# Query-block loads and saves at the boundary between the projection phase and the attention phase: earlier issue, shared semaphores and relocated completion waits

A Trainium2 kernel in raw Bass, reviewed for correctness before it was run.

## The reference

~~~python
import numpy as np
import jax
import jax.numpy as jnp
def _softmax(x, axis=-1):
    return jax.nn.softmax(x, axis=axis)
def _gelu(x):
    return jax.nn.gelu(x, approximate=True)
def _silu(x):
    return jax.nn.silu(x)
def _sigmoid(x):
    return jax.nn.sigmoid(x)
def _layernorm(x, axis=-1, eps=1e-05):
    m = jnp.mean(x, axis=axis, keepdims=True)
    v = jnp.var(x, axis=axis, keepdims=True)
    return (x - m) / jnp.sqrt(v + eps)
def _scatter_add(tgt, idx, src, axis=0):
    return tgt.at[idx].add(src)
def _segment_sum(src, seg, n):
    return jax.ops.segment_sum(src, seg, n)
kernel_name = 'mk_prb_d1_jaxref_r8_5cb91b'
def setup_inputs(seed: int=0):
    np.random.seed(seed)
    _w = jnp.asarray
    def _L0_attn_setup():
        import jax, jax.numpy as jnp
        import numpy as np
        NUM_HEADS = 16
        key = jax.random.key(seed)
        ks = jax.random.split(key, 11)
        B, S, D = (4, 128, 128)
        M = 128
        hd = D // NUM_HEADS
        s = 0.02
        return {'x': jax.random.normal(ks[0], (B, S, D), jnp.float32), 'Wq': jax.random.normal(ks[1], (D, D), jnp.float32) * s, 'bq': jax.random.normal(ks[2], (D,), jnp.float32) * s, 'Wk': jax.random.normal(ks[3], (D, D), jnp.float32) * s, 'bk': jax.random.normal(ks[4], (D,), jnp.float32) * s, 'Wv': jax.random.normal(ks[5], (D, D), jnp.float32) * s, 'bv': jax.random.normal(ks[6], (D,), jnp.float32) * s, 'Wo': jax.random.normal(ks[7], (D, D), jnp.float32) * s, 'bo': jax.random.normal(ks[8], (D,), jnp.float32) * s, 'rel_k': jax.random.normal(ks[9], (2 * M + 1, hd), jnp.float32), 'rel_v': jax.random.normal(ks[10], (2 * M + 1, hd), jnp.float32)}
    _L0_attn_in = _L0_attn_setup()
    def _L0_ffn_setup():
        import jax, jax.numpy as jnp
        import numpy as np
        EPS = 1e-05
        def _quantize(W):
            gamma = jnp.mean(jnp.abs(W))
            return jnp.clip(jnp.round(W / (gamma + EPS)), -1.0, 1.0)
        key = jax.random.key(seed)
        k_x, k_w1, k_b1, k_w2, k_b2 = jax.random.split(key, 5)
        n_embd = 128
        d_ff = 4 * n_embd
        B, S = (4, 512)
        bound1 = 1.0 / np.sqrt(n_embd)
        bound2 = 1.0 / np.sqrt(d_ff)
        x = jax.random.normal(k_x, (B, S, n_embd), dtype=jnp.float32)
        W1 = jax.random.uniform(k_w1, (d_ff, n_embd), jnp.float32, -bound1, bound1)
        b1 = jax.random.uniform(k_b1, (d_ff,), jnp.float32, -bound1, bound1)
        W2 = jax.random.uniform(k_w2, (n_embd, d_ff), jnp.float32, -bound2, bound2)
        b2 = jax.random.uniform(k_b2, (n_embd,), jnp.float32, -bound2, bound2)
        return {'x': x, 'W1': W1, 'b1': b1, 'W2': W2, 'b2': b2}
    _L0_ffn_in = _L0_ffn_setup()
    _d = {'L0_attn_x': _L0_attn_in['x'], 'L0_attn_Wq': _L0_attn_in['Wq'], 'L0_attn_bq': _L0_attn_in['bq'], 'L0_attn_Wk': _L0_attn_in['Wk'], 'L0_attn_bk': _L0_attn_in['bk'], 'L0_attn_Wv': _L0_attn_in['Wv'], 'L0_attn_bv': _L0_attn_in['bv'], 'L0_attn_Wo': _L0_attn_in['Wo'], 'L0_attn_bo': _L0_attn_in['bo'], 'L0_attn_rel_k': _L0_attn_in['rel_k'], 'L0_attn_rel_v': _L0_attn_in['rel_v'], 'L0_ffn_W1': _L0_ffn_in['W1'], 'L0_ffn_b1': _L0_ffn_in['b1'], 'L0_ffn_W2': _L0_ffn_in['W2'], 'L0_ffn_b2': _L0_ffn_in['b2']}
    _x0 = _d['L0_attn_x']
    _d['L0_attn_x'] = jax.random.normal(jax.random.fold_in(jax.random.key(seed), 1), (16, 256, 128), dtype=_x0.dtype)
    del _x0
    return _d
def reference(L0_attn_x, L0_attn_Wq, L0_attn_bq, L0_attn_Wk, L0_attn_bk, L0_attn_Wv, L0_attn_bv, L0_attn_Wo, L0_attn_bo, L0_attn_rel_k, L0_attn_rel_v, L0_ffn_W1, L0_ffn_b1, L0_ffn_W2, L0_ffn_b2):
    def _L0_attn_ref(x, Wq, bq, Wk, bk, Wv, bv, Wo, bo, rel_k, rel_v):
        import jax, jax.numpy as jnp
        import numpy as np
        NUM_HEADS = 16
        B, S, D = x.shape
        H = NUM_HEADS
        hd = D // H
        M = (rel_k.shape[0] - 1) // 2
        def proj(W, b):
            return (x @ W.T + b).reshape(B, S, H, hd).transpose(0, 2, 1, 3)
        q = proj(Wq, bq)
        k = proj(Wk, bk)
        v = proj(Wv, bv)
        r = jnp.arange(S)
        idx = jnp.clip(r[None, :] - r[:, None], -M, M) + M
        rpk = rel_k[idx]
        rpv = rel_v[idx]
        content = jnp.einsum('bhqd,bhkd->bhqk', q, k)
        relative = jnp.einsum('bhqd,qkd->bhqk', q, rpk)
        scores = (content + relative) / jnp.sqrt(jnp.float32(hd))
        w = jax.nn.softmax(scores, axis=-1)
        out = jnp.einsum('bhqk,bhkd->bhqd', w, v) + jnp.einsum('bhqk,qkd->bhqd', w, rpv)
        out = out.transpose(0, 2, 1, 3).reshape(B, S, D)
        return out @ Wo.T + bo
    def _L0_ffn_ref(x, W1, b1, W2, b2):
        import jax, jax.numpy as jnp
        import numpy as np
        EPS = 1e-05
        def _quantize(W):
            gamma = jnp.mean(jnp.abs(W))
            return jnp.clip(jnp.round(W / (gamma + EPS)), -1.0, 1.0)
        Wq1 = _quantize(W1)
        Wq2 = _quantize(W2)
        h = jax.nn.relu(jnp.einsum('bsd,fd->bsf', x, Wq1) + b1)
        out = jnp.einsum('bsf,df->bsd', h, Wq2) + b2
        return out
    x = L0_attn_x
    xn = _layernorm(x, axis=-1)
    x = x + _L0_attn_ref(xn, L0_attn_Wq, L0_attn_bq, L0_attn_Wk, L0_attn_bk, L0_attn_Wv, L0_attn_bv, L0_attn_Wo, L0_attn_bo, L0_attn_rel_k, L0_attn_rel_v) + _L0_ffn_ref(xn, L0_ffn_W1, L0_ffn_b1, L0_ffn_W2, L0_ffn_b2)
    return x
_drawn_inputs = setup_inputs
def setup_inputs(seed=0):
    import zlib
    import numpy as np
    out = dict(_drawn_inputs(seed))
    spreads = {}
    factors = {'L0_attn_Wq': 8.0,
     'L0_attn_bq': 8.0,
     'L0_attn_Wk': 8.0,
     'L0_attn_bk': 200.0,
     'L0_attn_Wv': 21.439,
     'L0_attn_bv': 198.814,
     'L0_attn_Wo': 8.0,
     'L0_attn_bo': 200.0,
     'L0_attn_rel_k': 8.0,
     'L0_attn_rel_v': 8.0,
     'L0_ffn_b1': 8.0,
     'L0_ffn_b2': 200.0}
    for name, (base, spread) in spreads.items():
        noise = np.random.default_rng([zlib.crc32(name.encode()), seed]).standard_normal(out[name].shape)
        drawn = base * np.exp(spread * noise) if base else spread * noise
        out[name] = jnp.asarray(drawn.astype(out[name].dtype))
    for name, factor in factors.items():
        out[name] = (out[name] * factor).astype(out[name].dtype)
    return out
~~~

## The kernel before

This version passed the check below.

Parts that the change does not touch are left out, as marked.

~~~python
import math
from contextlib import ExitStack
import numpy as np
import concourse.bass as bass
from concourse import mybir
F32 = mybir.dt.float32
F16 = mybir.dt.float16
BF16 = mybir.dt.bfloat16
ALU = mybir.AluOpType
ACT = mybir.ActivationFunctionType
X_AXIS = mybir.AxisListType.X
B, S, D = 16, 256, 128
H = 16
HD = D // H
M = 128
NREL = 2 * M + 1
FF = 4 * D
P = 128
TOK = B * S
KH = S // P
FT = FF // P
G, HH = 4, 4
PARTS = 3
KR = PARTS * 32
QN = 32
NQB = S // QN
J, Q0 = 4, 8
BG = B // 8
UNITS = B
COLS = H * QN
CH = 4
NCH = TOK // (CH * P)
VD = HH * HD
VC = 2 * VD + 1
RC = 2 * HD + 1
QH = QN // 2
LO = COLS // 2
REL_PARTS = (4, 4, 4, 4, 5, 5, 6)
EW = 2 * S - 1 - 24
ESTART = EW - S
EWIN = S + Q0 - 1
PAD = S - 1 - M
NU = 2 * S - P
LN_EPS = 1e-5
Q_EPS = 1e-5
SCALE = 1.0 / math.sqrt(HD)
def wait(eng, sem, value):
    if isinstance(value, int) and value <= 0:
        return
    eng.wait_ge(sem, value)
def layer_kernel(nc, x, wqT, bq, wkT, bk, wvT, bv, woT, bo, rel_kT, rel_v, w1T, b1, w2T, b2, out):
    ctx = ExitStack()
    with ctx:
        def sb(name, shape, dt):
            return ctx.enter_context(nc.sbuf_tensor(name, shape, dt))
        def sem(name):
            return ctx.enter_context(nc.semaphore(name))
        q_dram = nc.dram_tensor("q_dram", (2, D, TOK), F16, kind="Internal").ap()
        relv_dram = nc.dram_tensor("relv_dram", (2 * S, HD), F32, kind="Internal").ap()
        y_dram = nc.dram_tensor("y_dram", (P, TOK // P, D), F32, kind="Internal").ap()
# ... lines 61 to 92 left out
        hid = carve([FT, CH * P])
        q_hi, q_lo = carve([TOK], F16), carve([TOK], F16)
        k_hi, k_lo = carve([TOK], F16), carve([TOK], F16)
        p32 = sb("p32", [P, 2, KH, COLS], F32)
# ... lines 97 to 99 left out
        eraw = p32_flat[0:KR, 2 * FF + CH * P:2 * FF + CH * P + EW]
        gvraw = attT[:, :, :].rearrange("p b s -> p (b s)")[:, 0:NU * HD].rearrange("p (u d) -> p u d", d=HD)
        wqkv = xr[:, 0, :, :].rearrange("p s d -> p (s d)")[:, 0:3 * D].rearrange("p (w n) -> p w n", w=3)
        bvb = xr[:, 0, :, :].rearrange("p s d -> p (s d)")[:, 3 * D:4 * D]
# ... lines 104 to 110 left out
        wthr = sb("wthr", [P, 4], F32)
        wneg = attT[:, :, :].rearrange("p b s -> p (b s)")[:, NU * HD:NU * HD + 2 * FF].rearrange("p (w n) -> p w n", w=2)
        vare = sb("vare", [P, 2, CH], F32)
        rstd = sb("rstd", [P, 2, CH], F32)
# ... lines 115 to 119 left out
        rden = sb("rden", [P, G], F32)
        rmask = sb("rmask", [P, G, HH], F32)
        obd = sb("obd", [P, 2, G, HH, HD], F32)
        obd_flat = obd[:, :, :, :, :].rearrange("p s g h d -> p (s g h d)")
        stats = obd_flat[:, 0:2 * CH * 6].rearrange("p (s t n) -> p s t n", s=2, t=CH)
        mv = obd_flat[:, 2 * CH * 6:2 * CH * 9].rearrange("p (s t n) -> p s t n", s=2, t=CH)
        obd2 = sb("obd2", [P, 2, 2, G, HH, HD], F16)
        rrden = sb("rrden", [P, QH], F32)
        rsum = sb("rsum", [P, QH, HD], F32)
        ps_s = ctx.enter_context(nc.psum_tensor("ps_s", [P, 2, KH, COLS], F32))
        ps_t = ctx.enter_context(nc.psum_tensor("ps_t", [P, 512], F32))
        ps_o = ctx.enter_context(nc.psum_tensor("ps_o", [P, 512], F32))
        ps_r = ctx.enter_context(nc.psum_tensor("ps_r", [P, 512], F32))
        ps_y = ctx.enter_context(nc.psum_tensor("ps_y", [P, 512], F32))
        q_out = [sem(f"q_out{i}") for i in range(BG)]
        build_first(nc, locals())
        build_main(nc, locals())
        build_last(nc, locals())
def build_first(nc, v):
    x, out = v["x"], v["out"]
    q_dram, relv_dram, y_dram = v["q_dram"], v["relv_dram"], v["y_dram"]
    v32 = v["v32"]
    x_sb, xn, xT, hid = v["x_sb"], v["xn"], v["xT"], v["hid"]
    q_hi, q_lo, k_hi, k_lo = v["q_hi"], v["q_lo"], v["k_hi"], v["k_lo"]
    kst, e4, v_sb, gv, gvraw, eraw = v["kst"], v["e4"], v["v_sb"], v["gv"], v["gvraw"], v["eraw"]
    wqkv, bvb, bobb, bo2b, onesf, bcol = v["wqkv"], v["bvb"], v["bobb"], v["bo2b"], v["onesf"], v["bcol"]
    wthr, wneg = v["wthr"], v["wneg"]
    w1_sb, wabs, wdiv, rcol = v["w1_sb"], v["wabs"], v["wdiv"], v["rcol"]
    stats, mv, vare, rstd, neghalf = v["stats"], v["mv"], v["vare"], v["rstd"], v["neghalf"]
    identf, identb, minus1, sel, hmask = v["identf"], v["identb"], v["minus1"], v["sel"], v["hmask"]
    ps_s, ps_t, ps_o, ps_r, ps_y = v["ps_s"], v["ps_t"], v["ps_o"], v["ps_r"], v["ps_y"]
    ps_f = ps_s[:, 1, 1, :]
    ctx = ExitStack()
    with ctx:
        def sem(name):
            return ctx.enter_context(nc.semaphore(name))
        w_in, ff_in, pad_in = sem("w_in"), sem("ff_in"), sem("pad_in")
        x_in = [sem(f"x_in{i}") for i in range(3)]
        relv_out, gv_in, pads_ready, e_in = sem("relv_out"), sem("gv_in"), sem("pads_ready"), sem("e_in")
        ones_ready, ident_ready, zero_ready = sem("ones_ready"), sem("ident_ready"), sem("zero_ready")
        dve_step, tab_ready = sem("dve_step"), sem("tab_ready")
        wabs_ready, gamma_ready, wq_ready = sem("wabs_ready"), sem("gamma_ready"), sem("wq_ready")
        var_ready, rstd_ready, xn_ready = sem("var_ready"), sem("rstd_ready"), sem("xn_ready")
        xnT_ready, xT_ready = sem("xnT_ready"), sem("xT_ready")
        q_ready, k_ready, v_ready = sem("q_ready"), sem("k_ready"), sem("v_ready")
        qhi_ready, khi_ready, qlo_ready, klo_ready = sem("qhi_ready"), sem("khi_ready"), sem("qlo_ready"), sem("klo_ready")
        v32_ready, v_copied, h_ready, hid_ready, f_ready, y_ready = sem("v32_ready"), sem("v_copied"), sem("h_ready"), sem("hid_ready"), sem("f_ready"), sem("y_ready")
        y_out = sem("y_out")
        kst_in = sem("kst_in")
        q_out = v["q_out"]
        block = ctx.enter_context(nc.Block())
        x_t = x.rearrange("b (h p) d -> p (b h) d", p=P)
        def loop(eng, body):
            body(0, False)
            with eng.Fori(1, NCH // 2 - 1) as i:
                body(i, False)
            body(NCH // 2 - 1, True)
        def tiles(i, p, n=CH):
            return bass.ds(i * (2 * n) + p * n, n)
        @block.sync
        def _(sp):
            half = TOK // P // 2
            sp.dma_start(x_sb[:, 0:CH, :], x_t[:, 0:CH, :]).then_inc(x_in[0], 16)
            sp.dma_start(wqkv[:, 0, :], v["wqT"]).then_inc(w_in, 16)
            sp.dma_start(wqkv[:, 1, :], v["wkT"]).then_inc(w_in, 16)
            sp.dma_start(wqkv[:, 2, :], v["wvT"]).then_inc(w_in, 16)
            sp.dma_start(bcol[:, 0:1], v["bq"].rearrange("(p o) -> p o", o=1)).then_inc(w_in, 16)
            sp.dma_start(bcol[:, 1:2], v["bk"].rearrange("(p o) -> p o", o=1)).then_inc(w_in, 16)
            with nc.allow_non_contiguous_dma(reason="512 bias values"):
                sp.dma_start(bcol[:, 2:2 + FT], v["b1"].rearrange("(t p) -> p t", p=P)).then_inc(w_in, 16)
            for t, src in ((bvb, "bv"), (bobb, "bo"), (bo2b, "b2")):
                sp.dma_start(t, v[src].rearrange("(o d) -> o d", o=1).to_broadcast([P, D])).then_inc(w_in, 16)
            sp.dma_start(x_sb[:, CH:half, :], x_t[:, CH:half, :]).then_inc(x_in[1], 16)
            sp.dma_start(x_sb[:, half:, :], x_t[:, half:, :]).then_inc(x_in[2], 16)
            sp.dma_start(relv_dram[0:PAD, :], v["rel_v"][0:1, :].to_broadcast([PAD, HD])).then_inc(relv_out, 16)
            sp.dma_start(relv_dram[PAD:PAD + NREL, :], v["rel_v"][:, :]).then_inc(relv_out, 16)
            sp.dma_start(relv_dram[PAD + NREL:2 * S, :],
                         v["rel_v"][NREL - 1:NREL, :].to_broadcast([2 * S - PAD - NREL, HD])).then_inc(relv_out, 16)
            sp.wait_ge(relv_out, 48)
            win = bass.AP(tensor=relv_dram.tensor, offset=0, ap=[[HD, P], [1, NU * HD]])
            sp.dma_start(gvraw.rearrange("p u d -> p (u d)"), win).then_inc(gv_in, 16)
            sp.wait_ge(pads_ready, 2)
            for s in range(PARTS):
                for j in range(J):
                    r0, c0 = 32 * s + HD * j, PAD - 24 + 8 * j
                    sp.dma_start(eraw[r0:r0 + HD, c0:c0 + NREL], v["rel_kT"]).then_inc(e_in, 16)
            def body(i, last):
                for p in range(2):
                    c = 2 * i + p
                    sp.wait_ge(klo_ready, c + 1)
                    for g in range(G):
                        for s, src in enumerate((k_hi, k_lo, k_hi)):
                            sp.dma_start(kst[32 * s:32 * s + 32, g, tiles(i, p, CH * P)],
                                         src[32 * g:32 * g + 32, tiles(i, p, CH * P)]).then_inc(kst_in, 16)
                    sp.wait_ge(y_ready, c + 1)
                    sp.dma_start(y_dram[:, tiles(i, p), :], x_sb[:, tiles(i, p), :]).then_inc(y_out, 16)
            loop(sp, body)
            sp.wait_ge(y_out, 16 * NCH)
            sp.wait_ge(kst_in, 16 * PARTS * G * NCH)
        @block.scalar
        def _(act):
            act.dma_start(w1_sb[:, 0, :], v["w1T"]).then_inc(ff_in, 16)
            act.dma_start(w1_sb[:, 1, :].rearrange("p (t n) -> p t n", t=FT),
                          v["w2T"].rearrange("(t p) n -> p t n", p=P)).then_inc(ff_in, 16)
            with nc.allow_non_contiguous_dma(reason="end rows of rel_k"):
                for end in range(2):
                    src = bass.AP(tensor=v["rel_kT"].tensor, offset=end * (NREL - 1), ap=[[0, KR // HD], [NREL, HD], [1, 1]])
                    act.dma_start(rcol[:, end:end + 1], src).then_inc(pad_in, 16)
            def copy_xT(c, p):
                wait(act, xnT_ready, c + 1)
                wait(act, f_ready, c - 1)
                nc.scalar.activation(xT[:, p, :], ps_t[:, :], ACT.Copy).then_inc(xT_ready, 1)
            copy_xT(0, 0)
            act.wait_ge(w_in, 144)
            def body(i, last):
                for p in range(2):
                    c = 2 * i + p
                    act.wait_ge(q_ready, c + 1)
                    for b in range(2):
                        dst = q_hi.rearrange("p (m b q) -> p m b q", m=NQB * J, b=B)[:, :, bass.ds(4 * i + 2 * p + b, 1), :]
                        ins = nc.scalar.activation(dst[:, :, 0, :], ps_o[:, S * b:S * b + S].rearrange("p (m q) -> p m q", q=Q0),
                                                   ACT.Identity, bias=bcol[:, 0:1])
                    ins.then_inc(qhi_ready, 1)
                    act.wait_ge(k_ready, c + 1)
                    nc.scalar.activation(k_hi[:, tiles(i, p, CH * P)], ps_r[:, :], ACT.Identity,
                                         bias=bcol[:, 1:2]).then_inc(khi_ready, 1)
                    for f in range(FT):
                        act.wait_ge(h_ready, c * FT + f + 1)
                        wait(act, f_ready, c)
                        nc.scalar.activation(hid[:, f, :], ps_s[:, 0, f % 2, :], ACT.Relu,
                                             bias=bcol[:, 2 + f:3 + f]).then_inc(hid_ready, 1)
                    if not (last and p == 1):
                        copy_xT(c + 1, 1 - p)
            loop(act, body)
        @block.gpsimd
        def _(pool):
            nc.gpsimd.memset(identf[:, :], 0.0).then_inc(zero_ready, 1)
            nc.gpsimd.memset(onesf, 1.0).then_inc(ones_ready, 1)
            nc.gpsimd.memset(neghalf[:, :], -0.5).then_inc(ones_ready, 1)
            pool.wait_ge(zero_ready, 1)
            nc.gpsimd.affine_select(out=identf[:, :], in_=identf[:, :], compare_op=ALU.not_equal, fill=1.0, base=0,
                                    pattern=[[-1, P]], channel_multiplier=1).then_inc(ident_ready, 1)
            pool.wait_ge(ones_ready, 2)
            def inverse_deviation(c, p):
                pool.wait_ge(var_ready, c + 1)
                nc.gpsimd.tensor_tensor(rstd[:, p, :], vare[:, p, :], neghalf[:, :], ALU.pow).then_inc(rstd_ready, 1)
            inverse_deviation(0, 0)
            nc.gpsimd.memset(v["qbd"][:, :, :, :, :], 0.0)
            nc.gpsimd.memset(v["qrel"][:, :, :, :, :], 0.0)
            def body(i, last):
                for p in range(2):
                    if not (last and p == 1):
                        inverse_deviation(2 * i + p + 1, 1 - p)
            loop(pool, body)
            for bg in range(BG):
                pool.wait_ge(qlo_ready, NCH // 2 * (bg + 1))
                for s, src in enumerate((q_hi, q_lo)):
                    pool.dma_start(q_dram[s].rearrange("p (a m c) -> a p m c", a=BG, m=NQB * J)[bg],
                                   src.rearrange("p (m a c) -> p m a c", a=BG, m=NQB * J)[:, :, bg, :]).then_inc(q_out[bg], 16)
        @block.vector
        def _(dve):
            done = [0]
            def step(ins):
                done[0] = done[0] + 1
                ins.then_inc(dve_step, 1)
                dve.wait_ge(dve_step, done[0])
            def norm(i, p, c):
                for t in range(CH):
                    last = nc.vector.bn_stats(stats[:, p, t, :], x_sb[:, bass.ds(i * 2 * CH + p * CH + t, 1), :][:, 0, :])
                step(last)
                st, m = stats[:, p, :, :], mv[:, p, :, :]
                nc.vector.tensor_tensor(m[:, :, 0], st[:, :, 1], st[:, :, 4], ALU.add)
# ... lines 292 to 300 left out
                for t in range(CH):
                    last = nc.vector.tensor_scalar(xn[:, p, t, :], x_sb[:, bass.ds(i * 2 * CH + p * CH + t, 1), :][:, 0, :],
                                                   mv[:, p, t, 0:1], rstd[:, p, t:t + 1], ALU.subtract, ALU.mult)
                last.then_inc(xn_ready, 1)
            dve.wait_ge(x_in[0], 16)
            norm(0, 0, 0)
# ... lines 307 to 309 left out
            for w in range(2):
                last = nc.vector.tensor_reduce(wabs[:, w:w + 1], w1_sb[:, w, :], X_AXIS, ALU.add,
                                               apply_absolute_value=True)
            last.then_inc(wabs_ready, 1)
            dve.wait_ge(gamma_ready, 1)
            step(nc.vector.tensor_scalar(wdiv[:, :], ps_f[:, 0:2], 1.0 / (FF * D), Q_EPS, ALU.mult, ALU.add))
# ... lines 316 to 337 left out
            start = done[0]
            def body(i, last):
                done[0] = start + i * 6
                for p in range(2):
# ... lines 342 to 345 left out
                    for b in range(2):
                        lo, hi = (t.rearrange("p (m b q) -> p m b q", m=NQB * J, b=B)[:, :, bass.ds(4 * i + 2 * p + b, 1), :][:, :, 0, :]
                                  for t in (q_lo, q_hi))
                        ins = nc.vector.scalar_tensor_tensor(
                            out=lo, in0=ps_o[:, S * b:S * b + S].rearrange("p (m q) -> p m q", q=Q0),
                            scalar=bcol[:, 0:1], in1=hi, op0=ALU.add, op1=ALU.subtract)
                    ins.then_inc(qlo_ready, 1)
                    dve.wait_ge(khi_ready, c + 1)
                    nc.vector.scalar_tensor_tensor(
# ... lines 355 to 373 left out
            dve.wait_ge(x_in[2], 16)
            dve.wait_ge(e_in, 16 * PARTS * J)
            nc.vector.tensor_copy(e4[:, :], eraw[:, :]).then_inc(tab_ready, 1)
            dve.wait_ge(gv_in, 16)
            nc.vector.tensor_copy(gv[:, :, 0:HD], gvraw).then_inc(tab_ready, 1)
            dve.wait_ge(tab_ready, 2)
            nc.vector.tensor_tensor(e4[32:64, :], eraw[32:64, :], e4[32:64, :], ALU.subtract)
            nc.vector.tensor_tensor(gv[:, :, HD + 1:RC], gvraw, gv[:, :, 0:HD], ALU.subtract)
# ... lines 382 to 385 left out
        def _(pe):
# ... lines 387 to 397 left out
            pe.wait_ge(w_in, 144)
            def body(i, last):
                for p in range(2):
                    c = 2 * i + p
                    pe.wait_ge(xT_ready, c + 1)
                    wait(pe, qlo_ready, c)
                    nc.tensor.matmul(ps_o[:, :], wqkv[:, 0, :], xT[:, p, :], start=True, stop=True).then_inc(q_ready, 1)
                    wait(pe, klo_ready, c)
# ... lines 406 to 410 left out
                    ins.then_inc(v_ready, 1)
                    if isinstance(i, int) and c == 0:
                        pe.wait_ge(wq_ready, 1)
                    for f in range(FT):
                        wait(pe, hid_ready, c * FT + f - 1)
                        nc.tensor.matmul(ps_s[:, 0, f % 2, :], w1_sb[:, 0, P * f:P * f + P], xT[:, p, :],
                                         start=True, stop=True).then_inc(h_ready, 1)
                    if not (last and p == 1):
                        transpose(c + 1, 1 - p)
                    pe.wait_ge(hid_ready, (c + 1) * FT)
# ... lines 421 to 429 left out
def build_main(nc, v):
    q_dram, q_out = v["q_dram"], v["q_out"]
    kst, e4, qbd, qrel, v_sb, gv, probs = v["kst"], v["e4"], v["qbd"], v["qrel"], v["v_sb"], v["gv"], v["probs"]
    s0, p32, rsum = v["s0"], v["p32"], v["rsum"]
    attT, xr, mx, mcol, mdiag = v["attT"], v["xr"], v["mx"], v["mcol"], v["mdiag"]
    obd2, gwin, ewin = v["obd2"], v["gwin"], v["ewin"]
    rden, rmask, obd, rrden, hmask, sel = v["rden"], v["rmask"], v["obd"], v["rrden"], v["hmask"], v["sel"]
    identb, minus1 = v["identb"], v["minus1"]
    ps_s, ps_o, ps_r, ps_y = v["ps_s"], v["ps_o"], v["ps_r"], v["ps_y"]
    ps_tb = v["ps_t"][:, 0:COLS // 2].bitcast(BF16).rearrange("p (g n) -> p g n", g=G)
    o_ps = ps_o[:, 0:G * (VD + 1)].rearrange("p (g e) -> p g e", g=G)
    r_ps = ps_r[:, 0:QH * RC].rearrange("p (q e) -> p q e", e=RC)
    y_ps = ps_y[:, 0:8 * QN].rearrange("p (b q) -> p b q", b=8)
    NDMA = 2 * PARTS * 4
    ctx = ExitStack()
    with ctx:
        def sem(name):
            return ctx.enter_context(nc.semaphore(name))
        q_in = [sem(f"q_in{i}") for i in range(2)]
        half_ready, half_copied = sem("half_ready"), sem("half_copied")
        scores_ready, max_ready, maxT_ready = sem("scores_ready"), sem("max_ready"), sem("maxT_ready")
        mcol_ready, mdiag_ready = sem("mcol_ready"), sem("mdiag_ready")
        shifted0, shifted, exp0_ready, hi0_ready = sem("shifted0"), sem("shifted"), sem("exp0_ready"), sem("hi0_ready")
        hi_ready, lo_ready, pool_lo_ready = sem("hi_ready"), sem("lo_ready"), sem("pool_lo_ready")
        rsum_ready, gwin_ready, ewin_ready = sem("rsum_ready"), sem("gwin_ready"), sem("ewin_ready")
        obd_hi_ready, obd_lo_ready = sem("obd_hi_ready"), sem("obd_lo_ready")
        exp_ready, pv_ready, rden_ready, rmask_ready, obd_ready = sem("exp_ready"), sem("pv_ready"), sem("rden_ready"), sem("rmask_ready"), sem("obd_ready")
        oT_ready, oT_copied = sem("oT_ready"), sem("oT_copied")
        rel_ready, rrden_ready, rel_copied = sem("rel_ready"), sem("rrden_ready"), sem("rel_copied")
        block = ctx.enter_context(nc.Block())
        def loop(eng, body):
            body(0, False)
            with eng.Fori(1, NQB - 1) as qb:
                body(qb, False)
            body(NQB - 1, True)
        def unit(qb, k):
            if k < 0 and isinstance(qb, int) and qb == 0:
                return None
            return (qb - 1, k + UNITS) if k < 0 else (qb, k)
        q_src = q_dram.rearrange("s (h d) (a n c) -> s a h d n c", d=HD, a=BG, n=NQB)
        @block.sync
        def _(sp):
            def body(qb, last):
                for bg in range(BG):
                    su = qb * BG + bg
                    if isinstance(qb, int) and qb == 0:
                        sp.wait_ge(q_out[bg], 32)
                    wait(sp, scores_ready, 8 * (su - 1))
                    for s in range(PARTS):
                        part = 1 if s == 2 else 0
                        for k in range(4):
                            src = q_src[part, bg].rearrange("(g k) d n c -> k d g n c", k=HH)[k, :, :, bass.ds(qb, 1), :]
                            sp.dma_start(qbd[32 * s + HD * k:32 * s + HD * k + HD, bg, :, k, :],
                                         src[:, :, 0, :]).then_inc(q_in[bg], 16)
                            src = q_src[part, bg].rearrange("h d n c -> d h n c")[:, :, bass.ds(qb, 1), 64 * k:64 * k + 64]
                            sp.dma_start(qrel[32 * s + HD * k:32 * s + HD * k + HD, bg, :, k, :],
                                         src[:, :, 0, :]).then_inc(q_in[bg], 16)
            loop(sp, body)
        @block.tensor
        def _(pe):
            def scores(qb, k):
                if k % 8 == 0:
                    pe.wait_ge(q_in[k // 8], (qb + 1) * (16 * NDMA))
                if k == 0:
                    pe.wait_ge(ewin_ready, qb + 1)
                for kh in range(KH):
                    wait(pe, (exp0_ready, exp_ready)[kh], UNITS * qb + k - 1)
                    bank = ps_s[:, k % 2, kh, :]
                    for g in range(G):
                        rhs = qbd[:, k // 8, g, :, :].rearrange("p h (j b q) -> p (h j) b q", j=J, b=8)[:, :, k % 8, :]
                        nc.tensor.matmul(bank[:, P * g:P * g + P], kst[:, g, S * k + P * kh:S * k + P * kh + P], rhs,
                                         start=(g == 0), stop=False, skip_group_check=True)
                    for q in range(Q0):
                        rhs = qrel[:, k // 8, :, :, :].rearrange("p h j (b q) -> p (h j) b q", b=8)[:, :, k % 8, q]
                        lhsT = ewin[:, P * kh + Q0 - 1 - q:P * kh + Q0 - 1 - q + P]
                        ins = nc.tensor.matmul(bank.rearrange("p (m q) -> p m q", q=Q0)[:, :, q], lhsT, rhs,
                                               start=False, stop=(q == Q0 - 1), skip_group_check=True)
                    ins.then_inc((half_ready, scores_ready)[kh], 1)
            def pv(qb, k):
# ... lines 509 to 513 left out
                for g in range(G):
                    for kh in range(KH):
                        hi, lo = (probs[:, k // 8, x, kh, k % 8, P * g:P * g + P] for x in range(2))
                        val = v_sb[:, KH * k + kh, g, :]
                        nc.tensor.matmul(o_ps[:, g, :], hi, val[:, 0:VD + 1], start=(g == 0 and kh == 0), stop=False,
                                         skip_group_check=True)
                        nc.tensor.matmul(o_ps[:, g, 0:VD], hi, val[:, VD + 1:VC], start=False, stop=False,
                                         skip_group_check=True)
                        ins = nc.tensor.matmul(o_ps[:, g, :], lo, val[:, 0:VD + 1], start=False,
                                               stop=(g == G - 1 and kh == KH - 1), skip_group_check=True)
                ins.then_inc(pv_ready, 1)
            def transposed(qb, k):
                pe.wait_ge(obd_lo_ready, UNITS * qb + k + 1)
                if k % 8 == 0:
                    wait(pe, oT_copied, BG * qb + k // 8)
                for x in range(2):
                    ins = nc.tensor.matmul(y_ps[:, k % 8, :], obd2[:, k % 2, x, :, :, :].rearrange("p g h d -> p (g h d)"), sel[:, :],
                                           start=(x == 0), stop=(x == 1))
                ins.then_inc(oT_ready, 1)
            def relative(qb, bg, part):
                first, last = sum(REL_PARTS[:part]), sum(REL_PARTS[:part + 1])
                if first % QH == 0:
                    wait(pe, rsum_ready, 2 * (BG * qb + bg) + first // QH)
                if first == 0 and bg == 0:
                    pe.wait_ge(gwin_ready, qb + 1)
                for q in range(first, last):
                    for kh in range(KH):
                        hi, lo = (probs[:, bg, x, kh, :, :].rearrange("p b (h q) -> p (b h) q", q=QN)[:, :, q] for x in range(2))
                        win = gwin[:, kh, QN - 1 - q, :]
                        nc.tensor.matmul(r_ps[:, q % QH, :], hi, win, start=(q % QH == 0 and kh == 0), stop=False,
                                         skip_group_check=True)
                        ins = nc.tensor.matmul(r_ps[:, q % QH, 0:HD + 1], lo, win[:, 0:HD + 1], start=False,
                                               stop=(q % QH == QH - 1 and kh == KH - 1), skip_group_check=True)
                if last % QH == 0:
                    ins.then_inc(rel_ready, 1)
            def relative_step(qb, k):
                for bg in range(BG):
                    for back in range(2):
                        part = k + UNITS * back - (10 + 8 * bg)
                        if 0 <= part < len(REL_PARTS) and not (back and isinstance(qb, int) and qb == 0):
                            relative(qb - back, bg, part)
            def body(qb, last):
                for k in range(UNITS):
                    n = UNITS * qb + k
# ... lines 558 to 564 left out
                    if k < UNITS - 1:
                        scores(qb, k + 1)
                    elif not last:
                        scores(qb + 1, 0)
                    pe.wait_ge(mdiag_ready, n + 1)
                    for kh in range(KH):
                        ins = nc.tensor.matmul(ps_s[:, k % 2, kh, :], minus1[:, :], mdiag[:, :, :].rearrange("p g n -> p (g n)"),
                                               start=False, stop=True, skip_group_check=True)
                        ins.then_inc((shifted0, shifted)[kh], 1)
                    if unit(qb, k - 4):
                        transposed(*unit(qb, k - 4))
                    relative_step(qb, k)
            scores(0, 0)
            loop(pe, body)
            transposed(NQB - 1, UNITS - 4)
            for k in (UNITS - 3, UNITS - 2, UNITS - 1):
                pv(NQB - 1, k)
                transposed(NQB - 1, k)
            relative(NQB - 1, 0, len(REL_PARTS) - 1)
            for part in range(len(REL_PARTS)):
                relative(NQB - 1, 1, part)
        @block.scalar
        def _(act):
            def copy_oT(qb, bg):
                act.wait_ge(oT_ready, 8 * (BG * qb + bg + 1))
                nc.scalar.activation(attT[:, 8 * bg:8 * bg + 8, bass.ds(qb * QN, QN)], y_ps[:, :, :],
                                     ACT.Copy).then_inc(oT_copied, 1)
            def copy_half(qb, k):
# ... lines 593 to 604 left out
            def high_part(qb, k):
                n = UNITS * qb + k
                act.wait_ge(exp0_ready, n + 1)
                if k % 8 == 0:
                    wait(act, rel_ready, 2 * (BG * qb + k // 8 - 1))
                nc.scalar.activation(probs[:, k // 8, 0, 0, k % 8, :], p32[:, k % 2, 0, :], ACT.Copy).then_inc(hi0_ready, 1)
                act.wait_ge(exp_ready, n + 1)
                nc.scalar.activation(probs[:, k // 8, 0, 1, k % 8, :], p32[:, k % 2, 1, :], ACT.Copy).then_inc(hi_ready, 1)
            def high_outputs(qb, k):
# ... lines 614 to 616 left out
                nc.scalar.activation(obd2[:, k % 2, 0, :, :, :], obd[:, k % 2, :, :, :], ACT.Copy).then_inc(obd_hi_ready, 1)
            def body(qb, last):
                for k in range(UNITS):
                    if unit(qb, k - 1):
# ... lines 621 to 623 left out
                    if k == 12:
                        copy_oT(qb, 0)
                    if k == 4 and unit(qb, -1):
                        copy_oT(qb - 1, 1)
                    if k < UNITS - 1:
                        copy_half(qb, k + 1)
                    elif not last:
                        copy_half(qb + 1, 0)
                    if unit(qb, k - 1):
                        high_part(*unit(qb, k - 1))
                    if k == UNITS - 2 and not last:
                        act.wait_ge(scores_ready, UNITS * (qb + 1))
                        rel_k_window(qb + 1)
                    if k == 9:
                        if unit(qb, -1):
                            act.wait_ge(rel_ready, 4 * qb)
                        for kh in range(KH):
                            win = gv[:, bass.ds(qb * -QN + (P * kh + S - QN), QN), :]
                            ins = nc.scalar.activation(gwin[:, kh, :, :], win, ACT.Copy)
                        ins.then_inc(gwin_ready, 1)
            def rel_k_window(qb):
                nc.scalar.activation(ewin[:, :], e4[:, bass.ds(qb * -QN + (ESTART - Q0 + 1), EWIN)], ACT.Copy).then_inc(ewin_ready, 1)
            rel_k_window(0)
            copy_half(0, 0)
            act.wait_ge(q_out[1], 32)
            loop(act, body)
            exponentials(NQB - 1, UNITS - 1)
            high_part(NQB - 1, UNITS - 1)
            for k in range(UNITS - 4, UNITS):
                high_outputs(NQB - 1, k)
            copy_oT(NQB - 1, 1)
        def low_part(engine, k, kh, c0, c1):
            return engine.tensor_tensor(probs[:, k // 8, 1, kh, k % 8, c0:c1], p32[:, k % 2, kh, c0:c1],
                                        probs[:, k // 8, 0, kh, k % 8, c0:c1], ALU.subtract)
        @block.gpsimd
        def _(pool):
            def low_outputs(qb, k):
                pool.wait_ge(obd_hi_ready, UNITS * qb + k + 1)
                nc.gpsimd.tensor_tensor(obd2[:, k % 2, 1, :, :, :], obd[:, k % 2, :, :, :], obd2[:, k % 2, 0, :, :, :],
                                        ALU.subtract).then_inc(obd_lo_ready, 1)
            def low_parts(qb, k):
                pool.wait_ge(hi0_ready, UNITS * qb + k + 1)
                low_part(nc.gpsimd, k, 0, LO, COLS)
                pool.wait_ge(hi_ready, UNITS * qb + k + 1)
                low_part(nc.gpsimd, k, 1, 0, COLS).then_inc(pool_lo_ready, 1)
            def body(qb, last):
                for k in range(UNITS):
                    if unit(qb, k - 4):
                        low_outputs(*unit(qb, k - 4))
                    if unit(qb, k - 1):
                        low_parts(*unit(qb, k - 1))
            loop(pool, body)
            low_parts(NQB - 1, UNITS - 1)
            for k in range(UNITS - 4, UNITS):
                low_outputs(NQB - 1, k)
        @block.vector
        def _(dve):
# ... lines 681 to 691 left out
            def denominators_by_head(qb, k):
                dve.wait_ge(rden_ready, UNITS * qb + k + 1)
                nc.vector.tensor_tensor(rmask[:, :, :], rden[:, :].rearrange("p (g o) -> p g o", o=1).to_broadcast([P, G, HH]),
                                        hmask[:, :].rearrange("p (o h) -> p o h", o=1).to_broadcast([P, G, HH]),
                                        ALU.mult).then_inc(rmask_ready, 1)
# ... lines 697 to 703 left out
            def sum_relative(qb, bg, half):
                done = 2 * (BG * qb + bg) + half + 1
                dve.wait_ge(rel_ready, done)
                dve.wait_ge(rel_copied, done - 1)
                nc.vector.reciprocal(rrden[:, :], r_ps[:, :, HD]).then_inc(rrden_ready, 1)
                pairs = bass.AP(tensor=r_ps.tensor, offset=r_ps.offset,
                                ap=[list(r_ps.ap[0]), [RC, QH], [1, HD], [HD + 1, 2]])
# ... lines 711 to 718 left out
            def relative_of(qb, k):
                for bg in range(BG):
                    for half in range(2):
                        at = 14 + 8 * bg + 3 * half
                        if k == at % UNITS and (at < UNITS or unit(qb, -1)):
                            return qb - at // UNITS, bg, half
            def body(qb, last):
                for k in range(UNITS):
                    n = UNITS * qb + k
# ... lines 728 to 761 left out
def build_last(nc, v):
    xr, attT, identf, big, y_dram, out = v["xr"], v["attT"], v["identf"], v["big"], v["y_dram"], v["out"]
    ps_s, ps_t, ps_o, ps_r, ps_y = v["ps_s"], v["ps_t"], v["ps_o"], v["ps_r"], v["ps_y"]
    NT = TOK // P
# ... lines 766 to 773 left out
    with ctx:
        def sem(name):
            return ctx.enter_context(nc.semaphore(name))
# ... lines 777 to 779 left out
        PARTS_ = [(bg, qh) for bg in range(BG) for qh in range(KH)]
# ... lines 781 to 783 left out
        def _(sp):
            sp.dma_start(wo_sb, v["woT"]).then_inc(wo_in, 16)
            sp.dma_start(y_sb, y_dram[:, :, :]).then_inc(y_in, 16)
            for m, (bg, qh) in enumerate(PARTS_):
                sp.wait_ge(y_ready, 2 * (m + 1))
                sp.dma_start(out_t[qh, :, 8 * bg:8 * bg + 8, :], y_v[:, qh, 8 * bg:8 * bg + 8, :]).then_inc(y_out, 16)
            sp.wait_ge(y_out, 16 * len(PARTS_))
        @block.tensor
        def _(pe):
# ... lines 793 to 839 left out
def kernel(**inputs):
# ... lines 841 to 848 left out
    for name, short in names.items():
# ... lines 850 to 852 left out
        args[short] = nc.dram_tensor(f"in_{short}", a.shape, mybir.dt.from_np(a.dtype), kind="ExternalInput").ap()
    out = nc.dram_tensor("out", (B, S, D), F32, kind="ExternalOutput").ap()
# ... lines 855 to 858 left out
~~~

## The change

The change hides the latency between the projection phase and the attention phase. The `bg == 0` half of the first query block's `qbd` and `qrel` loads is issued during the projection phase, from the sync and scalar queues. The second half of the queries is saved from the sync queue, so it no longer queues behind the first half on gpsimd. The waits for the `kst` copies and for the FFN output store move from the end of the first block to the engines that need them in the attention phase, so `q_in`, `kst_in` and `y_out` become kernel-wide semaphores.

~~~diff
--- before.py
+++ after.py
@@ -131,11 +131,22 @@
         ps_o = ctx.enter_context(nc.psum_tensor("ps_o", [P, 512], F32))
         ps_r = ctx.enter_context(nc.psum_tensor("ps_r", [P, 512], F32))
         ps_y = ctx.enter_context(nc.psum_tensor("ps_y", [P, 512], F32))
         q_out = [sem(f"q_out{i}") for i in range(BG)]
+        q_in = [sem(f"q_in{i}") for i in range(BG)]
+        kst_in, y_out = sem("kst_in"), sem("y_out")
         build_first(nc, locals())
         build_main(nc, locals())
         build_last(nc, locals())
+QB0_LOADS = [(s, k) for s in range(PARTS) for k in range(4)]
+def load_qbd(eng, v, qb, bg, s, k):
+    src = v["q_dram"].rearrange("s (h d) (a n c) -> s a h d n c", d=HD, a=BG, n=NQB)[1 if s == 2 else 0, bg]
+    src = src.rearrange("(g k) d n c -> k d g n c", k=HH)[k, :, :, bass.ds(qb, 1), :]
+    eng.dma_start(v["qbd"][32 * s + HD * k:32 * s + HD * k + HD, bg, :, k, :], src[:, :, 0, :]).then_inc(v["q_in"][bg], 16)
+def load_qrel(eng, v, qb, bg, s, k):
+    src = v["q_dram"].rearrange("s (h d) (a n c) -> s a h d n c", d=HD, a=BG, n=NQB)[1 if s == 2 else 0, bg]
+    src = src.rearrange("h d n c -> d h n c")[:, :, bass.ds(qb, 1), 64 * k:64 * k + 64]
+    eng.dma_start(v["qrel"][32 * s + HD * k:32 * s + HD * k + HD, bg, :, k, :], src[:, :, 0, :]).then_inc(v["q_in"][bg], 16)
 def build_first(nc, v):
     x, out = v["x"], v["out"]
     q_dram, relv_dram, y_dram = v["q_dram"], v["relv_dram"], v["y_dram"]
     v32 = v["v32"]
@@ -156,18 +167,16 @@
         w_in, ff_in, pad_in = sem("w_in"), sem("ff_in"), sem("pad_in")
         x_in = [sem(f"x_in{i}") for i in range(3)]
         relv_out, gv_in, pads_ready, e_in = sem("relv_out"), sem("gv_in"), sem("pads_ready"), sem("e_in")
         ones_ready, ident_ready, zero_ready = sem("ones_ready"), sem("ident_ready"), sem("zero_ready")
-        dve_step, tab_ready = sem("dve_step"), sem("tab_ready")
+        dve_step, tab_ready, zero_q = sem("dve_step"), sem("tab_ready"), sem("zero_q")
         wabs_ready, gamma_ready, wq_ready = sem("wabs_ready"), sem("gamma_ready"), sem("wq_ready")
         var_ready, rstd_ready, xn_ready = sem("var_ready"), sem("rstd_ready"), sem("xn_ready")
         xnT_ready, xT_ready = sem("xnT_ready"), sem("xT_ready")
         q_ready, k_ready, v_ready = sem("q_ready"), sem("k_ready"), sem("v_ready")
         qhi_ready, khi_ready, qlo_ready, klo_ready = sem("qhi_ready"), sem("khi_ready"), sem("qlo_ready"), sem("klo_ready")
         v32_ready, v_copied, h_ready, hid_ready, f_ready, y_ready = sem("v32_ready"), sem("v_copied"), sem("h_ready"), sem("hid_ready"), sem("f_ready"), sem("y_ready")
-        y_out = sem("y_out")
-        kst_in = sem("kst_in")
-        q_out = v["q_out"]
+        q_out, kst_in, y_out = v["q_out"], v["kst_in"], v["y_out"]
         block = ctx.enter_context(nc.Block())
         x_t = x.rearrange("b (h p) d -> p (b h) d", p=P)
         def loop(eng, body):
             body(0, False)
@@ -175,8 +184,13 @@
                 body(i, False)
             body(NCH // 2 - 1, True)
         def tiles(i, p, n=CH):
             return bass.ds(i * (2 * n) + p * n, n)
+        def save_queries(eng, bg):
+            eng.wait_ge(qlo_ready, NCH // 2 * (bg + 1))
+            for s, src in enumerate((q_hi, q_lo)):
+                eng.dma_start(q_dram[s].rearrange("p (a m c) -> a p m c", a=BG, m=NQB * J)[bg],
+                              src.rearrange("p (m a c) -> p m a c", a=BG, m=NQB * J)[:, :, bg, :]).then_inc(q_out[bg], 16)
         @block.sync
         def _(sp):
             half = TOK // P // 2
             sp.dma_start(x_sb[:, 0:CH, :], x_t[:, 0:CH, :]).then_inc(x_in[0], 16)
@@ -205,18 +219,24 @@
                     sp.dma_start(eraw[r0:r0 + HD, c0:c0 + NREL], v["rel_kT"]).then_inc(e_in, 16)
             def body(i, last):
                 for p in range(2):
                     c = 2 * i + p
+                    if last and p == 1:
+                        sp.wait_ge(q_out[0], 32)
+                        sp.wait_ge(zero_q, 2)
+                        for s, k in QB0_LOADS[:8]:
+                            load_qbd(sp, v, 0, 0, s, k)
+                        save_queries(sp, 1)
                     sp.wait_ge(klo_ready, c + 1)
                     for g in range(G):
                         for s, src in enumerate((k_hi, k_lo, k_hi)):
                             sp.dma_start(kst[32 * s:32 * s + 32, g, tiles(i, p, CH * P)],
                                          src[32 * g:32 * g + 32, tiles(i, p, CH * P)]).then_inc(kst_in, 16)
                     sp.wait_ge(y_ready, c + 1)
                     sp.dma_start(y_dram[:, tiles(i, p), :], x_sb[:, tiles(i, p), :]).then_inc(y_out, 16)
             loop(sp, body)
-            sp.wait_ge(y_out, 16 * NCH)
-            sp.wait_ge(kst_in, 16 * PARTS * G * NCH)
+            for s, k in QB0_LOADS[8:]:
+                load_qbd(sp, v, 0, 0, s, k)
         @block.scalar
         def _(act):
             act.dma_start(w1_sb[:, 0, :], v["w1T"]).then_inc(ff_in, 16)
             act.dma_start(w1_sb[:, 1, :].rearrange("p (t n) -> p t n", t=FT),
@@ -250,8 +270,12 @@
                                              bias=bcol[:, 2 + f:3 + f]).then_inc(hid_ready, 1)
                     if not (last and p == 1):
                         copy_xT(c + 1, 1 - p)
             loop(act, body)
+            act.wait_ge(q_out[0], 32)
+            act.wait_ge(zero_q, 2)
+            for s, k in QB0_LOADS:
+                load_qrel(act, v, 0, 0, s, k)
         @block.gpsimd
         def _(pool):
             nc.gpsimd.memset(identf[:, :], 0.0).then_inc(zero_ready, 1)
             nc.gpsimd.memset(onesf, 1.0).then_inc(ones_ready, 1)
@@ -263,20 +287,17 @@
             def inverse_deviation(c, p):
                 pool.wait_ge(var_ready, c + 1)
                 nc.gpsimd.tensor_tensor(rstd[:, p, :], vare[:, p, :], neghalf[:, :], ALU.pow).then_inc(rstd_ready, 1)
             inverse_deviation(0, 0)
-            nc.gpsimd.memset(v["qbd"][:, :, :, :, :], 0.0)
-            nc.gpsimd.memset(v["qrel"][:, :, :, :, :], 0.0)
+            nc.gpsimd.memset(v["qbd"][:, :, :, :, :], 0.0).then_inc(zero_q, 1)
             def body(i, last):
                 for p in range(2):
                     if not (last and p == 1):
                         inverse_deviation(2 * i + p + 1, 1 - p)
+                    if isinstance(i, int) and i + p == 0:
+                        nc.gpsimd.memset(v["qrel"][:, :, :, :, :], 0.0).then_inc(zero_q, 1)
             loop(pool, body)
-            for bg in range(BG):
-                pool.wait_ge(qlo_ready, NCH // 2 * (bg + 1))
-                for s, src in enumerate((q_hi, q_lo)):
-                    pool.dma_start(q_dram[s].rearrange("p (a m c) -> a p m c", a=BG, m=NQB * J)[bg],
-                                   src.rearrange("p (m a c) -> p m a c", a=BG, m=NQB * J)[:, :, bg, :]).then_inc(q_out[bg], 16)
+            save_queries(pool, 0)
         @block.vector
         def _(dve):
             done = [0]
             def step(ins):
@@ -444,9 +465,9 @@
     ctx = ExitStack()
     with ctx:
         def sem(name):
             return ctx.enter_context(nc.semaphore(name))
-        q_in = [sem(f"q_in{i}") for i in range(2)]
+        q_in = v["q_in"]
         half_ready, half_copied = sem("half_ready"), sem("half_copied")
         scores_ready, max_ready, maxT_ready = sem("scores_ready"), sem("max_ready"), sem("maxT_ready")
         mcol_ready, mdiag_ready = sem("mcol_ready"), sem("mdiag_ready")
         shifted0, shifted, exp0_ready, hi0_ready = sem("shifted0"), sem("shifted"), sem("exp0_ready"), sem("hi0_ready")
@@ -465,26 +486,22 @@
         def unit(qb, k):
             if k < 0 and isinstance(qb, int) and qb == 0:
                 return None
             return (qb - 1, k + UNITS) if k < 0 else (qb, k)
-        q_src = q_dram.rearrange("s (h d) (a n c) -> s a h d n c", d=HD, a=BG, n=NQB)
         @block.sync
         def _(sp):
             def body(qb, last):
                 for bg in range(BG):
                     su = qb * BG + bg
                     if isinstance(qb, int) and qb == 0:
+                        if bg == 0:
+                            continue
                         sp.wait_ge(q_out[bg], 32)
                     wait(sp, scores_ready, 8 * (su - 1))
                     for s in range(PARTS):
-                        part = 1 if s == 2 else 0
                         for k in range(4):
-                            src = q_src[part, bg].rearrange("(g k) d n c -> k d g n c", k=HH)[k, :, :, bass.ds(qb, 1), :]
-                            sp.dma_start(qbd[32 * s + HD * k:32 * s + HD * k + HD, bg, :, k, :],
-                                         src[:, :, 0, :]).then_inc(q_in[bg], 16)
-                            src = q_src[part, bg].rearrange("h d n c -> d h n c")[:, :, bass.ds(qb, 1), 64 * k:64 * k + 64]
-                            sp.dma_start(qrel[32 * s + HD * k:32 * s + HD * k + HD, bg, :, k, :],
-                                         src[:, :, 0, :]).then_inc(q_in[bg], 16)
+                            load_qbd(sp, v, qb, bg, s, k)
+                            load_qrel(sp, v, qb, bg, s, k)
             loop(sp, body)
         @block.tensor
         def _(pe):
             def scores(qb, k):
@@ -573,8 +590,9 @@
                         ins.then_inc((shifted0, shifted)[kh], 1)
                     if unit(qb, k - 4):
                         transposed(*unit(qb, k - 4))
                     relative_step(qb, k)
+            pe.wait_ge(v["kst_in"], 16 * PARTS * G * NCH)
             scores(0, 0)
             loop(pe, body)
             transposed(NQB - 1, UNITS - 4)
             for k in (UNITS - 3, UNITS - 2, UNITS - 1):
@@ -645,8 +663,9 @@
                 nc.scalar.activation(ewin[:, :], e4[:, bass.ds(qb * -QN + (ESTART - Q0 + 1), EWIN)], ACT.Copy).then_inc(ewin_ready, 1)
             rel_k_window(0)
             copy_half(0, 0)
             act.wait_ge(q_out[1], 32)
+            act.wait_ge(v["y_out"], 16 * NCH)
             loop(act, body)
             exponentials(NQB - 1, UNITS - 1)
             high_part(NQB - 1, UNITS - 1)
             for k in range(UNITS - 4, UNITS):
~~~

## The check

The check is the build for the chip, then a run in the instruction-level simulator with its race detector on. The run must end, and the outputs must be finite and agree with the reference within bounds. The ways it can end:

A. it passes
B. a data race: two accesses to the same memory (SBUF, PSUM or DRAM) that nothing orders, a PSUM bank conflict among them
C. a semaphore race: a wait that different increments can meet, or an increment or clear that is not ordered with a wait and can change what the wait sees
D. deadlock or hang: instructions wait on each other for ever, whether the build finds the cycle, the simulator stops, or the run times out
E. NaN or inf turns up in an output or on the way
F. wrong values: finite, but they differ from the reference by more than the check allows
G. a read of memory that was never written or still holds another tile's data, or an access out of bounds
H. the build refuses the kernel: no space, an operand or instruction that the hardware rules do not allow, or a check of the builder such as low-precision accumulation
I. the chip stops the program with an error

## The review, before the run

The riskiest part is the removal of `sp.wait_ge(y_out, 16 * NCH)` and `sp.wait_ge(kst_in, ...)` from the end of the first block. Copies out of `k_hi`, `k_lo`, `x_sb`, `q_hi` and `q_lo` can now be in flight when the attention phase starts.

**What may overwrite those sources.** The carve list is left out, but its sizes can be worked out. `x_sb` takes 16 KiB, `xn` 4, `xT` 4, `hid` 8 and the four f16 arrays 32, which makes 64 KiB per partition. `probs` as 2·2·2·8·512 two-byte elements is also 64 KiB, so the overlay is very likely `probs`. Buffers live beside `probs`, such as `s0` and `ewin`, then cannot lie in it. `rel_k_window(0)` and `copy_half(0, 0)` already ran ahead of the `q_out[1]` wait.

The first `probs` write is `high_part` inside ACT's loop.
- ACT has by then waited for `q_out[1]` at 32 and `y_out` at 128. It waited for `q_out[0]` in the first block.
- The `kst` reads are covered through PE. It waits for `kst_in` before `scores(0, 0)`, and `high_part` needs `exp0_ready`, which follows those scores.
- The Pool `low_part` waits for `hi0_ready`. The DVE share subtracts the same high part, so it must follow it too.

**`kst` and `y_dram`.** PE is the reader of `kst` and now waits itself. `y_dram` is read in `build_last`; ACT's `y_out` wait precedes the end of the main block. Earlier cross-block data such as `e4`, written by DVE and read by ACT, already relies on that block join.

**Counts.**
- NCH is 8, and the loop runs trips 0, 1, 2, 3 with two chunks each. `y_out` reaches 8·16 = 128 and `kst_in` reaches 3·4·8·16 = 1536; both waits ask for the full total.
- `q_in[0]` gets 8 + 4 `qbd` loads from SP and 12 `qrel` loads from ACT. That is 24·16 = 384, equal to `16 * NDMA`.
- Main skips only `bg == 0` at block 0, so `q_in[1]` still gets its 24.
- Two queues raise `q_in[0]`, but only the full sum meets the wait. The next round on it needs `scores_ready` at 8, which PE raises after passing 384.
- `q_out[0]` gets two Pool DMAs and `q_out[1]` two SP DMAs, each totalling 32. The Trainium skill's DMA page says that only the full count means the data has landed, and these waits use full counts.

**Zero fill.** Both memsets raise `zero_q`, and both loaders wait for 2. The `qrel` memset runs only for Python `i + p == 0`, hence once. SP's own `zero_q` wait also orders its later `bg = 1` loads.

**Query save and load.** `save_queries(pool, 0)` waits for `qlo_ready` at 4, which covers batches 0 to 7. `save_queries(sp, 1)` waits for 8. DVE raises `qlo_ready` after reading `q_hi`, so ACT's writes are covered as well. The two saves write disjoint `a` halves of `q_dram`, and the loads read half 0 after `q_out[0]`.

**Deadlock.** At chunk 7 SP stops for `q_out[0]`. Pool needs `var_ready` at 8 and `qlo_ready` at 4, and neither depends on that SP point. No visible code in the first block waits for `kst_in` or `y_out`. ACT stops only after its loop, and Pool needs nothing from ACT after that.

**Overwrites of `qbd` and `qrel`.** Round 1 overwrites half 0 after `scores_ready` reaches 8, so PE has read it and the first loads have landed.

**Shapes and dtypes.** The helpers reproduce the old slices exactly, f16 to f16. The innermost runs are contiguous, and the HWDGE queues accept plain copies. Each of the moved save's two DMAs is about 4096 short runs, or 256 per engine, far below the limit of 65,535 in the Trainium skill's DMA page. The arithmetic is untouched.

**Least trust.** The block boundary with its unseen overlay comes first. Next is the outer semaphore named `y_out`, which stays alive while `build_last` has a variable `y_out` of its own; the line that makes that one is left out, so it may have the same semaphore name. A builder that insisted on unique live names would refuse two of the same name, but nothing shown says that it does.

A 84%, B 5%, C 3%, D 2%, E 0.5%, F 1%, G 1%, H 3%, I 0.5%

Forecast: A

## The result

The version passed the check.

## Which parts matter

Each of these was run through the same check:

- the change without its part at lines 267 to 278 (from `nc.gpsimd.memset(v["qbd"][:, :, :, :, :], 0.0)`) of the kernel before: deadlocked ("DeadlockException: Deadlock detected! / simulate(): machine quiescent with 5 timeline(s) still parked — deadlock: /   core 0 I-1527: parked on SemWait { wait: SyncWait { sync_type: semaphore, id: 97, ant_name: Some("barrier_Pool_Activation_PE_DVE_SP_release"), wait_mode: sem_ge_imm, wait_value: Some(1), wait_reg: None }, receive_overhead_ns: 12 }")

## Why

**Zero fill before the early loads.** Each `qbd` and `qrel` load fills only part of a zeroed buffer, so each buffer's memset must finish before any load writes that buffer. In the earlier version the loads were in the next block, so the block join ordered them. Now the half-0 loads of query block 0 are issued in the same block, from SP and ACT, and `zero_q` gives the order. The `qbd` memset adds one. The `qrel` memset adds one under `if isinstance(i, int) and i + p == 0`, which holds only in trip 0 with `p` equal to 0. The dynamic trips have no Python integer, and in the last trip `i` is 3. The total is 2, and both loaders use `wait_ge(zero_q, 2)`.

The run with a part left out bears on this. It puts the old Pool code back: both memsets without increments, and Pool saving both halves. In code order, Pool passes its memsets, its loop and both saves without raising `zero_q`. SP, in chunk 7, passes `sp.wait_ge(q_out[0], 32)` because Pool has saved half 0, then stops at `sp.wait_ge(zero_q, 2)`. ACT stops at the same count after its loop. No other line shown raises `zero_q`, so the engines that finish the block can only park at its end. The report, "machine quiescent with 5 timeline(s) still parked", prints one wait, on a barrier whose name lists Pool, Activation, PE, DVE and SP. That fits this reading, although it does not print the `zero_q` waits.

The barrier's name points to a join of all five engines at the end of the block. What shows here that the `kst` and `y_dram` DMAs that SP has already issued have landed is their full semaphore count, which is why the relocated waits matter.

**Relocated completion waits.** `kst_in` ends at 3·4·8·16 = 1536, and PE waits for `16 * PARTS * G * NCH` before `scores(0, 0)`. `y_out` ends at 8·16 = 128, and ACT waits for `16 * NCH` before its loop, next to the `q_out[1]` wait. The first `probs` write shown is in `high_part`, inside that loop and after `exp0_ready`, so it follows PE's `kst_in` wait as well. Dropping ACT's wait could let `probs` overwrite `x_sb` while the store still reads it, if the two overlap (not run).

**Semaphore lifetime.** The DMAs that raise `q_in`, `kst_in` and `y_out` can finish after the first block ends. All three are therefore created in `layer_kernel`. Left in the inner stack, a semaphore would be released while increments could still be due (not run).

**Counts on `q_in[0]`.** SP issues 8 and then 4 `qbd` loads, and ACT issues 12 `qrel` loads. That is 24·16 = 384, which is `16 * NDMA`. Main skips half 0 of block 0 with `continue`. The next round on half 0 waits for `scores_ready` at 8, which PE raises only after passing 384, so increments of two rounds never mix.

**Saving the queries.** `save_queries(pool, 0)` waits for 4 and `save_queries(sp, 1)` for 8. Each half receives exactly two DMAs, or 32. Keeping the Pool loop over both halves would save half 1 twice, with increments for `q_out[1]` that add up to 64.

**Not settled.** The overlay of `probs` on the first block's buffers is inferred from sizes, since the carving lines are left out. No run removes the `y_out` wait, the `kst_in` wait or the outer semaphores separately. The left-out run removed the increments and the save change together, so it does not test the save split alone.

## On a chip

The pass does not show whether the earlier loads save time, or how the DMAs now in flight across the block boundary interleave on hardware. The Trainium skill's DMA page says data has landed only at the full increment, and by the code each of these waits asks for the full total. Nothing shown is a run on a chip.

## The review in hindsight

The forecast was right. The deciding steps were counting `zero_q` to 2 from the two memsets, finding 24 loads on `q_in[0]`, and following the removed waits to PE and ACT.

The deadlock paragraph has a small gap. It says "At chunk 7 SP stops for `q_out[0]`" and checks what Pool needs to raise that. It does not list the next line, `sp.wait_ge(zero_q, 2)`, or ACT's identical wait. By the code, these are the waits that can never be met in the left-out run. The zero-fill paragraph had the increments, and the two needed joining: both memsets come before Pool's save and need nothing from SP's chunk 7.

The worry that the build might refuse the name `y_out` is answered as far as this build goes, since the build accepted the kernel. The overlay was fairly marked as inferred.

## What to carry to other kernels

When a load moves ahead of a block join, list every order the join supplied, such as a zero fill before a partial write, and find the semaphore that now supplies it. Count its increments on the producing engine over static and dynamic trips: the run without Pool's part deadlocked, and in that version no line raised the semaphore that two engines wait on. When a completion wait moves past the join, check that the semaphore outlives the block and that every reader or overwriter is ordered after a wait for the full total.
